# A change to a kernel

A Trainium2 kernel in raw Bass. Each change is traced through the code before it is run; then its result is given, and at the end why.

## The inputs

From the reference program:

~~~python
kernel_name = 'mk_gnn_preln_d2_gnn_r32_77c346'
~~~

The reference program's inputs, by name, type and shape:

~~~text
x: float32 [3125, 160]
src: int32 [53125]
dst: int32 [53125]
edge_attr_4: float32 [53125, 4]
edge_attr_64: float32 [53125, 64]
node_vec1: float32 [3125, 1]
L0_gnn_lin1_ws: float32 [64, 64]
L0_gnn_lin1_wv: float32 [32, 32]
L0_gnn_fc_w1: float32 [64, 64]
L0_gnn_fc_w2: float32 [64, 224]
L0_gnn_sc_ws: float32 [64, 96]
L0_gnn_sc_wv: float32 [32, 32]
L0_gnn_lin2_ws: float32 [96, 96]
L0_gnn_lin2_wv: float32 [128, 32]
L1_gnn_wm000: float32 [64, 1, 64]
L1_gnn_wm011: float32 [64, 1, 32]
L1_gnn_wm101: float32 [32, 1, 32]
L1_gnn_wm110: float32 [32, 1, 64]
L1_gnn_lm0: float32 [64, 64]
L1_gnn_lm1: float32 [32, 32]
L1_gnn_wu000: float32 [64, 64, 64]
L1_gnn_wu011: float32 [64, 32, 32]
L1_gnn_wu101: float32 [32, 64, 32]
L1_gnn_wu110: float32 [32, 32, 64]
L1_gnn_lu0: float32 [64, 64]
L1_gnn_lu1: float32 [32, 32]
~~~

## The kernel

This version passes the check below. Parts that the changes do not touch are left out, as marked.

~~~python
import concourse.bass as bass
from concourse import mybir
from contextlib import ExitStack
P = 128
N_NODES, N_EDGES = 3125, 53125
S_CH, V_CH = 64, 32
D = S_CH + 3 * V_CH
NODE_TILES = 2 * (-(-N_NODES // (2 * P)))
N_PAD = NODE_TILES * P
EDGE_TILES = 8
ITEM = EDGE_TILES * P
ITEMS = -(-N_EDGES // ITEM)
assert ITEMS % 2 == 0 and NODE_TILES % 2 == 0
E_PAD = (ITEMS + 1) * ITEM
V3 = 3 * V_CH
FC = 64
W_COLS = 2 * S_CH + 3 * V_CH
AGG = (S_CH + V_CH) + 3 * (S_CH + V_CH + 2 * V_CH)
GROUP = S_CH + 3 * V_CH
T1_COLS = 2 * D + V_CH + V3
MSG = D + V_CH
TABLES = 4
TRASH = N_PAD
T_PAD = N_PAD + P
EPS = 1e-5
def weights_into(w):
    r = lambda n: float(n) ** -0.5
    f96 = r(S_CH + V_CH)
    return [
        (w["lin1s"][:, :], r(S_CH)), (w["lin1v"][:, :], r(V_CH)), (w["fc2"][:, :], r(FC)),
        (w["scs"][:, :], r(S_CH)), (w["scv"][:, :], r(V_CH)),
        (w["l2s"][0:S_CH, :], r(96) / 4), (w["l2s"][S_CH:96, :], r(96) * r(3) / 4),
        (w["l2v"][0:96, :], r(128) / 4), (w["l2v"][96:128, :], r(128) * r(2) / 4),
        (w["r1s"][:, 0:64], f96), (w["r1s"][:, 64:128], r(S_CH)), (w["r1s"][:, 128:160], f96),
        (w["r1v"][:, 0:V3], f96), (w["r1v"][:, V3:2 * V3], r(V_CH)),
        (w["wa"][S_CH:96, :], f96 * r(3)),
        (w["u000"][:, :], r(5120)), (w["u110"][:, :], r(5120) * r(3)),
        (w["u011"][:, :], r(4096)), (w["u101"][:, :], r(4096)),
        (w["lu0"][:, :], r(S_CH)), (w["lu1"][:, :], r(V_CH)),
    ]
def build(nc, x_in, a_in, dst_in, dstrow_in, src_in, srcrow_in, ea_in, es_in, ident_in, iota_in,
# ... lines 42 to 44 left out
    ALU, ACT, AX = mybir.AluOpType, mybir.ActivationFunctionType, mybir.AxisListType
    ds = bass.ds
    UN = NODE_TILES // 2
    ctx = ExitStack()
    with ctx:
        def sb(name, shape, dt=f32):
            return ctx.enter_context(nc.sbuf_tensor(name, shape, dt))
        def sem(name):
            return ctx.enter_context(nc.semaphore(name))
        def two(name):
            return [sem(f"{name}{s}") for s in range(2)]
        h0_tab = nc.dram_tensor("h0_tab", [N_PAD, D], f32, kind="Internal").ap()
        agg0 = nc.dram_tensor("agg0", [N_PAD, AGG], f32, kind="Internal").ap()
        t1_tab = nc.dram_tensor("t1_tab", [N_PAD, T1_COLS], f32, kind="Internal").ap()
        agg1 = [nc.dram_tensor(f"agg1_{k}", [T_PAD, MSG], f32, kind="Internal").ap() for k in range(TABLES)]
        ident = sb("ident", [P, P])
        iota = sb("iota", [P, P])
        cols = sb("cols", [P, 4])
        win = sb("win", [P, NODE_TILES + 1])
        ones = sb("ones", [P, P])
        zero = sb("zero", [P, (T_PAD // P) * MSG // 2])
        w = {"lin1s": sb("w_lin1s", [64, 64]), "lin1v": sb("w_lin1v", [96, 96]),
             "fc1": sb("w_fc1", [64, 64]), "fc2": sb("w_fc2", [64, W_COLS]),
             "scs": sb("w_scs", [64, 96]), "scv": sb("w_scv", [96, 96]),
             "l2s": sb("w_l2s", [96, 96]), "l2v": sb("w_l2v", [128, 32]),
# ... lines 70 to 73 left out
        X = sb("X", [P, NODE_TILES * D])
# ... lines 75 to 91 left out
        hs = sb("hs", [P, 2, D])
        hts = sb("hts", [64, 2, P])
        htv = sb("htv", [96, 2, P])
        h0s = sb("h0s", [P, 2, D])
        aggt = sb("aggt", [P, 2, AGG])
        crs = sb("crs", [P, 2, 3, V_CH])
        midts = sb("midts", [96, 2, P])
        midtv = sb("midtv", [P, 2, 3 * P])
        sig = sb("sig", [P, 2, 96])
# ... lines 101 to 112 left out
        def carve(*shapes):
            at, views = 0, []
            for shape in shapes:
                n = 1
                for d in shape[1:]:
                    n *= d
                v = arena[0:shape[0], at:at + n]
                names = "abcd"[:len(shape) - 1]
                views.append(v.rearrange(f"p ({' '.join(names)}) -> p {' '.join(names)}",
                                         **dict(zip(names, shape[1:]))) if len(names) > 1 else v)
                at += n
            assert at <= 14336
            return views
        srci = sb("srci", [P, 2, EDGE_TILES], i32)
        ea = sb("ea", [P, 2, EDGE_TILES, 4])
        est, hid, gath, sel, xw, aggs = carve(
            [64, 2, ITEM], [64, 2, ITEM], [P, 2, EDGE_TILES, D], [P, 2, 4, P], [P, 2, 2 * S_CH + 3 * V3],
            [P, 2, AGG])
        rel = sb("rel", [P, 2, EDGE_TILES])
        dstrow, srcrow, t1w, pick, same, msg, tz, tx, outm = carve(
# ... lines 133 to 145 left out
        PS = ctx.enter_context(nc.psum_tensor("PS", [P, 8, 512], f32))
        loaded = sem("loaded")
        loaded_bd = sem("loaded_bd")
        zeroed = sem("zeroed")
        scaled = sem("scaled")
        cleared = sem("cleared")
        setup = sem("setup")
        base_mm = sem("base_mm")
        far_mm = sem("far_mm")
        flag_ready = sem("flag_ready")
# ... lines 156 to 159 left out
        n0_h, n0_tr, n0_cp, n0_mm, n0_out = (sem(f"n0_{k}") for k in ("h", "tr", "cp", "mm", "out"))
        n0_stored = two("n0_stored")
        l0_loaded = two("l0_loaded")
        gathered = [[sem(f"gathered{s}_{j}") for j in range(EDGE_TILES)] for s in range(2)]
        rel_ready = sem("rel_ready")
        hid_mm, hid_ready, w_done, x_ready, scat_done, agg_evac = (
            sem(k) for k in ("hid_mm", "hid_ready", "w_done", "x_ready", "scat_done", "agg_evac"))
# ... lines 167 to 169 left out
        n1_h, n1_crs, n1_mid, n1_tr, n1_cp, n1_mm, n1_sig, n1_g, n1_x = (
            sem(f"n1_{k}") for k in ("h", "crs", "mid", "tr", "cp", "mm", "sig", "g", "x"))
# ... lines 172 to 187 left out
                                     "g", "r", "yt", "y"))
        stored = two("stored")
        CREDITS = [(n0_tr, 2), (n0_cp, 2), (n0_mm, 2), (n0_out, 2),
                   (hid_mm, 4), (hid_ready, 2), (w_done, 16), (x_ready, 16), (scat_done, 2), (agg_evac, 2),
                   (n1_tr, 2), (n1_cp, 2), (n1_mm, 2), (n1_g, 2), (n1_x, 2),
                   (n1b_tr, 2), (n1b_cp, 2), (n1b_mm, 2), (n1b_out, 2),
                   (gath_mm, 8), (msg_ready, 8), (ded_done, 8), (out_ready, 2), (idx_ready, 2),
# ... lines 195 to 197 left out
        def settle(eng):
            eng.nop(nofuse=True)
        def v3(ap):
            return ap.rearrange("p (c k) -> p k c", k=3)
        def by3(ap):
            return ap.rearrange("p (k c) -> p k c", k=3)
        def items(eng, body, general):
            if not general:
                with eng.Fori(0, ITEMS // 2) as u:
                    for s in range(2):
                        body(u, s, 2 * u + s, None)
            else:
                with eng.Fori(0, ITEMS) as i:
                    with eng.Fori(0, NODE_TILES // 2) as q:
                        for s in range(2):
                            body(i * (NODE_TILES // 2) + q, s, i, 2 * q + s)
        def uses(general):
            return ITEMS * NODE_TILES if general else ITEMS
        def by_input(eng, part):
            eng.wait_ge(flag_ready, 1)
            bad = eng.value_load(flag[0:1, 0:1], min_val=0, max_val=E_PAD)
            with eng.If(bad < 1):
                part(False)
            with eng.Else():
                part(True)
        @block.sync
        def _(sp):
            for sm, n in CREDITS:
                sp.sem_inc(sm, n)
            loads = [
                (X[:, :].rearrange("p (t d) -> p t d", d=D), x_in.rearrange("(t p) d -> p t d", p=P)),
                (attr[:, :], a_in), (dsti[:, :], dst_in), (ident[:, :], ident_in), (iota[:, :], iota_in),
                (cols[:, :], cols_in), (win[:, :], win_in),
                (w["lin1s"][:, :], lin1_ws), (w["fc1"][:, :], fc_w1),
                (w["fc2"][:, 0:64], fc_w2[:, 64:128]), (w["fc2"][:, 64:128], fc_w2[:, 0:64]),
                (w["fc2"][:, 128:W_COLS], fc_w2[:, 128:W_COLS]),
                (w["scs"][:, :], sc_ws), (w["l2s"][:, :], lin2_ws), (w["l2v"][:, :], lin2_wv),
                (w["r1s"][:, 0:64], wm000.rearrange("u o w -> u (o w)")), (w["r1s"][:, 64:128], lm0),
                (w["r1s"][:, 128:160], wm011.rearrange("u o w -> u (o w)")),
# ... lines 237 to 252 left out
            for name, c0, src in blocks:
                for k in range(3):
                    sp.dma_start(w[name][32 * k:32 * k + 32, c0 + 32 * k:c0 + 32 * k + 32], src)\
                        .then_inc(loaded_bd, 16)
            for table, width in [(agg0, NODE_TILES * AGG // 6)] + [(a, T_PAD // P * MSG // 2) for a in agg1]:
                flat = table.rearrange("(p r) c -> p (r c)", p=P)
                for c in range(0, flat.shape[1], width):
                    sp.dma_start(flat[:, c:c + width], zero[:, 0:width]).then_inc(cleared, 16)
            with sp.Fori(0, UN) as u:
                for s in range(2):
                    t = 2 * u + s
                    sp.wait_ge(n0_out, t + 3)
                    sp.dma_start(h0_tab[ds(t * P, P), :], h0s[:, s, :]).then_inc(n0_stored[s], 16)
            def load0(u, s, item, window):
                n = 2 * u + s
                sp.wait_ge(x_ready, 8 * n + 8)
                sp.wait_ge(hid_mm, 2 * n + 2)
                sp.dma_start(srci[:, s, :], src_in[ds(item, 1), :, :].rearrange("i p j -> (i p) j"))\
                    .then_inc(l0_loaded[s], 16)
                sp.dma_start(ea[:, s, :, :].rearrange("p j c -> p (j c)"),
                             ea_in[ds(item, 1), :, :].rearrange("i p j -> (i p) j")).then_inc(l0_loaded[s], 16)
                sp.dma_start(est[:, s, :], es_in[ds(item, 1), :, :].rearrange("i p j -> (i p) j"))\
                    .then_inc(l0_loaded[s], 16)
            def layer0(general):
                items(sp, load0, general)
                load0(uses(general) // 2, 0, ITEMS, None)
# ... lines 279 to 309 left out
            def layer1(general):
                items(sp, load1, general)
                load1(uses(general) // 2, 0, ITEMS, 0 if general else None)
            by_input(sp, layer1)
            sp.wait_ge(l1_done, 1)
            with sp.Fori(0, UN) as u:
                for s in range(2):
                    t = 2 * u + s
                    sp.wait_ge(n2a_tr, t + 1)
                    for k in range(TABLES):
                        sp.dma_start(tabs[:, s, k, :], agg1[k][ds(t * P, P), :]).then_inc(n2_loaded[s], 16)
            with sp.Fori(0, UN) as u:
                for s in range(2):
# ... lines 323 to 328 left out
        def _(pool):
            pool.memset(zero[:, :], 0.0).then_inc(zeroed, 1)
            for s in range(2):
                pool.wait_ge(n0_stored[s], 16 * UN)
            pool.wait_ge(cleared, 16 * N_CLEAR)
            def gather0(u, s):
                n = 2 * u + s
                pool.wait_ge(l0_loaded[s], 48 * (u + 1))
                for j in range(EDGE_TILES):
                    pool.wait_ge(x_ready, 8 * n + j + 1)
                    settle(pool)
                    pool.indirect_dma_start(
                        out=gath[:, s, j, :], out_offset=None, in_=h0_tab,
                        in_offset=bass.IndirectOffsetOnAxis(ap=srci[:, s, j:j + 1], axis=0),
                    ).then_inc(gathered[s][j], 16)
            def item0(u, s, item, window):
                n = 2 * u + s
                gather0(u + s, 1 - s)
                if window is None:
                    base = pool.value_load(dsti[0:1, ds(item * EDGE_TILES, 1)], min_val=0, max_val=N_NODES)
                else:
                    base = window * P
                pool.wait_ge(agg_evac, n + 3)
                pool.wait_ge(agg_added[1 - s], 16 * (u + s))
                pool.dma_start(agg0[ds(base, P), :], aggs[:, s, :], accum_op=ALU.add).then_inc(agg_added[s], 16)
            def layer0(general):
                gather0(0, 0)
                items(pool, item0, general)
                for s in range(2):
                    pool.wait_ge(agg_added[s], 8 * uses(general))
                for j in range(EDGE_TILES):
                    pool.wait_ge(gathered[0][j], 8 * uses(general) + 16)
                pool.sem_inc(l0_done, 1)
            by_input(pool, layer0)
# ... lines 363 to 376 left out
                        in_=outm[:, s, j, :], in_offset=None, compute_op=ALU.add,
                    ).then_inc(scattered[k][s], 16)
            def layer1(general):
                items(pool, item1, general)
                for k in range(TABLES):
                    for s in range(2):
                        pool.wait_ge(scattered[k][s], 16 * uses(general))
                pool.sem_inc(l1_done, 1)
# ... lines 385 to 402 left out
        def _(act):
            def normed(x_tiles, layer, t, s):
                act.activation(hs[:, s, 0:S_CH], x_tiles[:, ds(t * D, S_CH)], ACT.Relu,
                               scale=rstd[layer][:, ds(t, 1)], bias=shift[layer][:, ds(t, 1)])
                return act.activation(by3(hs[:, s, S_CH:D]), v3(x_tiles[:, ds(t * D + S_CH, V3)]), ACT.Relu,
                                      scale=rstd[layer][:, ds(t, 1)], bias=shift[layer][:, ds(t, 1)])
            act.wait_ge(loaded, 16 * N_LOADS)
            act.wait_ge(eps_ready, 1)
            act.activation(std[:, :], vareps[:, :], ACT.Sqrt).then_inc(std_ready, 1)
            act.wait_ge(norm_ready, 1)
            with act.Fori(0, UN) as u:
                for s in range(2):
                    t = 2 * u + s
                    act.wait_ge(n0_tr, t + 1)
                    normed(X, 0, t, s).then_inc(n0_h, 1)
                    act.wait_ge(n0_mm, t + 3)
                    act.wait_ge(n0_stored[s], 16 * u)
                    act.activation(h0s[:, s, :], PS[:, 2 + s, 0:D], ACT.Copy,
                                   scale=attr[:, ds(t, 1)]).then_inc(n0_out, 1)
            def silu(u, s):
                n = 2 * u + s
                act.wait_ge(w_done, 8 * n + 8)
                for h in range(2):
                    act.wait_ge(hid_mm, 2 * n + h + 5)
                    act.activation(hid[:, s, h * 512:(h + 1) * 512], PS[0:64, 2 + h, :], ACT.Silu,
                                   scale=float(FC) ** -0.5).then_inc(hid_ready, 1)
            def item0(u, s, item, window):
                n = 2 * u + s
                silu(u + s, 1 - s)
                act.wait_ge(scat_done, 8 * n + 10)
                act.wait_ge(agg_added[s], 16 * u)
                ba, bb = 4 + 2 * s, 5 + 2 * s
                groups = aggs[:, s, 96:AGG].rearrange("p (k g) -> p k g", k=3)
                act.activation(aggs[:, s, 0:64], PS[:, ba, 0:64], ACT.Copy)
                act.activation(aggs[:, s, 64:96], PS[:, ba, 352:384], ACT.Copy)
                act.activation(groups[:, :, 0:64], by3(PS[:, ba, 160:352]), ACT.Copy)
                act.activation(groups[:, :, 64:96], by3(PS[:, ba, 64:160]), ACT.Copy)
                act.activation(groups[:, :, 96:160], by3(PS[:, bb, 0:192]), ACT.Copy).then_inc(agg_evac, 1)
            def layer0(general):
                silu(0, 0)
                items(act, item0, general)
# ... lines 444 to 471 left out
            def vcopy(u, s, m):
                q = m % 2
                pair = 8 * u + 4 * s + m
                act.wait_ge(gath_mm, pair + 9)
                act.wait_ge(ded_done, pair + 7)
                act.activation(msg[:, q, :, 0:D], PS[:, 2 * q:2 * q + 2, D:2 * D], ACT.Copy).then_inc(v_ready, 1)
# ... lines 478 to 491 left out
            def layer1(general):
                vcopy(0, 0, 0)
                items(act, item1, general)
# ... lines 495 to 501 left out
            def head(t, s):
                act.wait_ge(n2_y, t + 1)
                act.activation(a_s[:, s, :], A1[:, ds(t * D, D)], ACT.Copy)
                normed(X1, 1, t, s).then_inc(n2_h, 1)
# ... lines 506 to 516 left out
        def _(dve):
            steps = [0]
            def step(ins):
                steps[0] += 1
                ins.then_inc(setup, 1)
                dve.wait_ge(setup, steps[0])
            def tile_stats(x_tiles, t, s, counted):
                settle(dve)
                dve.bn_stats(bn6[:, s, :], x_tiles[:, ds(t * D, D)]).then_inc(counted, 1)
                dve.wait_ge(counted, 3 * t + 1)
                settle(dve)
                dve.bn_aggr(bn2[:, s, :], bn6[:, s, :]).then_inc(counted, 1)
                dve.wait_ge(counted, 3 * t + 2)
                dve.tensor_copy(moments[:, ds(t, 1), :].rearrange("p o m -> p (o m)"), bn2[:, s, :])\
                    .then_inc(counted, 1)
# ... lines 532 to 553 left out
                dve.memset(shift[l][:, NODE_TILES:], 0.0)
            step(dve.memset(ones[:, :], 1.0))
            dve.wait_ge(loaded, 16 * N_LOADS)
            dve.wait_ge(loaded_bd, 16 * 15)
            for ap, factor in weights_into(w):
                last = dve.tensor_scalar(ap, ap, factor, None, ALU.mult)
            last.then_inc(scaled, 1)
            step(dve.tensor_copy(dstf[:, :], dsti[:, :]))
            dve.sem_inc(base_mm, 1)
# ... lines 563 to 575 left out
            with dve.Fori(0, UN) as u:
                for s in range(2):
                    t = 2 * u + s
                    dve.wait_ge(n0_tr, t + 3)
                    dve.wait_ge(n0_mm, t + 1)
                    dve.tensor_copy(hts[:, s, :], PS[0:64, s, 0:128])
                    dve.tensor_copy(htv[:, s, :], PS[0:96, s, 128:256]).then_inc(n0_cp, 1)
            def item0(u, s, item, window):
                n = 2 * u + s
                dve.wait_ge(l0_loaded[s], 48 * (u + 1))
                base = basef[:, ds(item, 1)] if window is None else win[:, ds(window, 1)]
                dve.tensor_scalar(rel[:, s, :], dstf[:, ds(item * EDGE_TILES, EDGE_TILES)], base, None,
                                  ALU.subtract).then_inc(rel_ready, 1)
                dve.wait_ge(rel_ready, n + 1)
                for j in range(EDGE_TILES):
                    b = j % 2
                    tile = 8 * n + j
                    dve.wait_ge(scat_done, tile + 1)
                    for k in range(4):
                        dve.tensor_scalar(sel[:, b, k, :], iota[:, :], rel[:, s, j:j + 1], ea[:, s, j, k:k + 1],
                                          ALU.is_equal, ALU.mult)
                    dve.wait_ge(w_done, tile + 17)
                    dve.wait_ge(gathered[s][j], 16 * (u + 1))
                    dve.tensor_tensor(xw[:, b, 0:128].rearrange("p (i c) -> p i c", i=2),
                                      PS[:, b, 0:128].rearrange("p (i c) -> p i c", i=2),
                                      gath[:, s, j, 0:64].unsqueeze(1).to_broadcast([P, 2, 64]), ALU.mult)
                    dve.tensor_tensor(xw[:, b, 128:].rearrange("p (i k c) -> p i k c", i=3, k=3),
                                      PS[:, b, 128:224].rearrange("p (i c) -> p i c", i=3).unsqueeze(2)
                                      .to_broadcast([P, 3, 3, 32]),
                                      by3(gath[:, s, j, 64:160]).unsqueeze(1).to_broadcast([P, 3, 3, 32]),
                                      ALU.mult).then_inc(x_ready, 1)
            by_input(dve, lambda general: items(dve, item0, general))
            dve.wait_ge(l0_done, 1)
            with dve.Fori(0, UN) as u:
                for s in range(2):
                    t = 2 * u + s
                    dve.wait_ge(n1_loaded[s], 16 * (u + 1))
                    q = lambda g, i: aggt[:, s, 96 + GROUP * g + 96 + 32 * i:96 + GROUP * g + 128 + 32 * i]
                    dve.tensor_tensor(crs[:, s, 0, :], q(2, 1), q(1, 1), ALU.subtract)
                    dve.tensor_tensor(crs[:, s, 1, :], q(0, 1), q(2, 0), ALU.subtract)
                    dve.tensor_tensor(crs[:, s, 2, :], q(1, 0), q(0, 0), ALU.subtract).then_inc(n1_crs, 1)
                    dve.wait_ge(n1_crs, t + 1)
                    dve.tensor_copy(aggt[:, s, 96:AGG].rearrange("p (k g) -> p k g", k=3)[:, :, 96:128],
                                    crs[:, s, :, :]).then_inc(n1_mid, 1)
                    dve.wait_ge(n1_tr, t + 3)
                    dve.wait_ge(n1_mm, t + 1)
                    dve.tensor_copy(hts[:, s, :], PS[0:64, s, 0:128])
# ... lines 623 to 660 left out
            def indices(u, s):
                n = 2 * u + s
                dve.wait_ge(rank_mm, n + 1)
                for k in range(TABLES):
                    dve.wait_ge(scattered[k][s], 32 * u)
                dve.tensor_scalar(again[:, :], PS[:, 6, 8 * s:8 * s + 8], cols[:, 2:3], 2.5, ALU.mult, ALU.is_gt)
                dve.tensor_scalar(away[:, :], srcf[:, s, :], -1.0, cols[:, 3:4], ALU.mult, ALU.add)\
                    .then_inc(idx_step, 1)
                dve.wait_ge(idx_step, 2 * n + 1)
                dve.tensor_tensor(moved[:, :], again[:, :], away[:, :], ALU.mult).then_inc(idx_step, 1)
                dve.wait_ge(idx_step, 2 * n + 2)
                dve.tensor_tensor(scidx[:, s, :], moved[:, :], srcf[:, s, :], ALU.add).then_inc(idx_ready, 1)
# ... lines 673 to 698 left out
            def prepare_next(u, s, item, window):
                if window is None:
                    prepare(u + s, 1 - s, item + 1, None)
                elif s == 0:
                    prepare(u, 1, item, window + 1)
                else:
                    prepare(u + 1, 0, item, window + 1)
            def layer1(general):
                prepare(0, 0, 0, 0 if general else None)
                indices(0, 0)
                items(dve, item1, general)
# ... lines 710 to 725 left out
            def copies(t, s):
                dve.wait_ge(n2_tr, t + 1)
                dve.tensor_copy(hts[:, s, :], PS[0:64, 0, 0:128])
                dve.tensor_copy(htv[:, s, :], PS[0:96, 0, 128:256])
                dve.tensor_copy(ats[:, s, :], PS[0:64, 0, 256:384]).then_inc(n2_cp, 1)
            def times(out_ap, banks, by):
                return dve.tensor_tensor(
                    out_ap.rearrange("p k (i w) -> p k i w", w=32),
                    banks.rearrange("p b (i w) -> p (b i) w", w=32).unsqueeze(1).to_broadcast([P, 3, 32, 32]),
                    by3(by).unsqueeze(3).to_broadcast([P, 3, 32, 32]), ALU.mult)
# ... lines 736 to 766 left out
        def _(pe):
            def mm(o, l, r, start=True, stop=True):
                return pe.matmul(o, l, r, start=start, stop=stop, skip_group_check=True)
            def turn(o, src):
                return pe.transpose(o, src, ident[:, :])
# ... lines 772 to 780 left out
            with pe.Fori(0, UN) as u:
                for s in range(2):
# ... lines 783 to 785 left out
                    turn(PS[0:96, s, 128:256], hs[:, s, 64:160])
                    turn(PS[0:64, s, 0:128], hs[:, s, 0:64]).then_inc(n0_tr, 1)
                    pe.wait_ge(n0_cp, t + 3)
                    pe.wait_ge(n0_out, t + 1)
                    mm(PS[:, 2 + s, 0:64], hts[:, s, :], w["lin1s"][:, :])
                    mm(PS[:, 2 + s, 64:160], htv[:, s, :], w["lin1v"][:, :]).then_inc(n0_mm, 1)
            def hidden(u, s):
                n = 2 * u + s
                pe.wait_ge(l0_loaded[s], 48 * (u + 1))
                for h in range(2):
                    pe.wait_ge(hid_ready, 2 * n + h + 1)
                    settle(pe)
                    mm(PS[0:64, 2 + h, :], w["fc1"][:, :], est[:, s, h * 512:(h + 1) * 512]).then_inc(hid_mm, 1)
            def radial(u, s, j):
                n = 2 * u + s
                pe.wait_ge(x_ready, 8 * n + j + 15)
                if j % 4 == 0:
                    pe.wait_ge(hid_ready, 2 * n + j // 4 + 3)
                mm(PS[:, j % 2, 0:W_COLS], hid[:, s, j * P:(j + 1) * P], w["fc2"][:, :]).then_inc(w_done, 1)
            def item0(u, s, item, window):
                n = 2 * u + s
                ba, bb = 4 + 2 * s, 5 + 2 * s
                for j in range(EDGE_TILES):
                    b = j % 2
                    first, last = j == 0, j == EDGE_TILES - 1
                    if first:
                        pe.wait_ge(agg_evac, n + 1)
                    pe.wait_ge(x_ready, 8 * n + j + 17)
                    mm(PS[:, ba, 0:160], sel[:, b, 0, :], xw[:, b, 64:224], first, last)
                    for k in range(3):
                        o = sel[:, b, 1 + k, :]
                        mm(PS[:, ba, 160 + 64 * k:224 + 64 * k], o, xw[:, b, 0:64], False, last)
                        mm(PS[:, ba, 352:384], o, xw[:, b, 224 + 32 * k:256 + 32 * k], False, last)
                        f = xw[:, b, 320:416].rearrange("p (j c) -> p j c", j=3)
                        f = (f[:, 1:3, :], f[:, 0:3:2, :], f[:, 0:2, :])[k]
                        done = mm(PS[:, bb, 64 * k:64 * k + 64].rearrange("p (j c) -> p j c", j=2), o, f,
                                  first and k == 0, last)
                    done.then_inc(scat_done, 1)
                    if j < 6:
                        radial(u, s, j + 2)
                    else:
                        radial(u + s, 1 - s, j - 6)
                    if j == 3:
                        hidden(u + s, 1 - s)
            def layer0(general):
                hidden(0, 0)
                radial(0, 0, 0)
                radial(0, 0, 1)
                items(pe, item0, general)
            by_input(pe, layer0)
            pe.wait_ge(l0_done, 1)
            with pe.Fori(0, UN) as u:
                for s in range(2):
                    t = 2 * u + s
                    pe.wait_ge(n1_h, t + 1)
                    pe.wait_ge(n1_mid, t + 1)
                    pe.wait_ge(n1_cp, t + 1)
                    turn(PS[0:96, s, 128:256], hs[:, s, 64:160])
                    turn(PS[0:64, s, 0:128], hs[:, s, 0:64])
                    turn(PS[0:96, s, 256:384], aggt[:, s, 0:96])
                    for k in range(3):
                        last = turn(PS[:, 2 + s, P * k:P * k + P], aggt[:, s, 96 + GROUP * k:96 + GROUP * k + P])
                    last.then_inc(n1_tr, 1)
                    pe.wait_ge(n1_cp, t + 3)
                    pe.wait_ge(n1_g, t + 1)
# ... lines 851 to 854 left out
                    for k in range(3):
                        last = mm(o[:, 96 + 32 * k:128 + 32 * k], midtv[:, s, P * k:P * k + P], w["l2v"][:, :],
                                  False, True)
                    last.then_inc(n1_mm, 1)
            with pe.Fori(0, UN) as u:
                for s in range(2):
# ... lines 861 to 869 left out
            def pickup(u, s, m):
                pair = 8 * u + 4 * s + m
                q = m % 2
                if m == 0:
                    pe.wait_ge(l1_loaded[s], 80 * (u + 1))
                    pe.wait_ge(pick_ready, 2 * u + s + 1)
                pe.wait_ge(msg_ready, pair + 7)
                for i in range(2):
                    j = 2 * m + i
                    last = mm(PS[:, 2 * q + i, 0:T1_COLS], pick[:, s, j * P:(j + 1) * P], t1w[:, s, :])
                last.then_inc(gath_mm, 1)
            def rank(u, s):
                n = 2 * u + s
                pe.wait_ge(pick_ready, n + 1)
                pe.wait_ge(idx_ready, n + 1)
                for j in range(EDGE_TILES):
                    last = mm(PS[:, 6, 8 * s + j:8 * s + j + 1], same[:, s, j * P:(j + 1) * P], cols[:, 1:2])
                last.then_inc(rank_mm, 1)
# ... lines 888 to 903 left out
            def layer1(general):
                rank(0, 0)
                pickup(0, 0, 0)
                items(pe, item1, general)
# ... lines 908 to 918 left out
            def head(t, s):
                pe.wait_ge(n2_h, t + 1)
                pe.wait_ge(n2_cp, t + 1)
                turn(PS[0:96, 0, 128:256], hs[:, s, 64:160])
                turn(PS[0:64, 0, 0:128], hs[:, s, 0:64])
                turn(PS[0:64, 0, 256:384], a_s[:, s, 0:64]).then_inc(n2_tr, 1)
            def tables(t, s):
                pe.wait_ge(n2_cp, t + 2)
                for i, (l, r) in enumerate(((hts, "u011"), (ats, "u101"))):
                    pe.wait_ge(n2_p, 2 * t + i + 1)
                    for h in range(2):
                        last = mm(PS[:, 1 + 2 * i + h, :], l[:, s, :], w[r][:, 512 * h:512 * (h + 1)])
                    last.then_inc(n2_t, 1)
            def turn4(t, e):
                c, h = divmod(e, 2)
                if h == 0 and c < 4:
                    pe.wait_ge(n2_z, 4 * t + c + 1)
                if h == 0 and c == 4:
                    pe.wait_ge(n2_g, 5 * t + 5)
                pe.wait_ge(n2_ev, 10 * t + e + 1)
                z = zout[:, c % 2, :] if c < 4 else gz[:, 0, :]
                for i in range(4):
                    last = turn(PS[:, 5 + h, P * i:P * i + P], z[:, 512 * h + P * i:512 * h + P * i + P])
                last.then_inc(n2_half, 1)
            def main4(t, e):
                pe.wait_ge(n2_ev, 10 * t + e + 3)
                wt, b0 = ("u000", 4 * e) if e < 8 else ("u110", 4 * (e - 8))
                for i in range(4):
                    last = mm(PS[:, 7, 0:64], zt[:, e % 2, P * i:P * i + P],
                              w[wt][:, 64 * (b0 + i):64 * (b0 + i + 1)], False, e == 9 and i == 3)
                last.then_inc(n2_main, 1)
            head(0, 0)
            tables(0, 0)
            with pe.Fori(0, UN) as u:
                for s in range(2):
# ... lines 954 to 963 left out
                    for i in range(32):
                        last = mm(by3(PS[:, 7, 64:160]), ident[:, :], prod[:, :, 32 * i:32 * i + 32], False, i == 31)
                    last.then_inc(n2_id, 1)
                    head(t + 1, 1 - s)
                    turn4(t, 8)
                    turn4(t, 9)
                    main4(t, 8)
                    main4(t, 9)
                    tables(t + 1, 1 - s)
N_LOADS = 25
N_CLEAR = 6 + 2 * TABLES
def kernel(**inputs):
    import numpy as np
    import concourse.bacc as bacc
    from concourse.bass_utils import run_bass_kernel_spmd
    src, dst = np.asarray(inputs["src"]), np.asarray(inputs["dst"])
    x, attr = np.asarray(inputs["x"]), np.asarray(inputs["node_vec1"])
    ea, es = np.asarray(inputs["edge_attr_4"]), np.asarray(inputs["edge_attr_64"])
    def padded(a, n, value=0):
        return np.concatenate([a, np.full((n - a.shape[0],) + a.shape[1:], value, a.dtype)])
    src, dst = padded(src, E_PAD, N_NODES), padded(dst, E_PAD, N_NODES)
    ea, es = padded(ea, E_PAD), padded(es, E_PAD)
    n = ITEMS + 1
    p = np.arange(P)
    cols = np.stack([p, 2.0 ** (64 - p), 2.0 ** (p - 64), TRASH + p], 1).astype(np.float32)
    arrays = {
        "x_in": padded(x, N_PAD),
        "a_in": padded(attr, N_PAD).reshape(NODE_TILES, P).T,
        "dst_in": dst.reshape(n * EDGE_TILES, P).T,
        "dstrow_in": dst.reshape(n, ITEM),
        "src_in": src.reshape(n, EDGE_TILES, P).transpose(0, 2, 1),
        "srcrow_in": src.reshape(n, ITEM),
        "ea_in": ea.reshape(n, EDGE_TILES, P, 4).transpose(0, 2, 1, 3).reshape(n, P, EDGE_TILES * 4),
        "es_in": es.reshape(n, ITEM, es.shape[1]).transpose(0, 2, 1),
        "ident_in": np.eye(P, dtype=np.float32),
        "iota_in": np.tile(p.astype(np.float32), (P, 1)),
        "cols_in": cols,
        "win_in": np.tile(np.append(P * np.arange(NODE_TILES), 0).astype(np.float32), (P, 1)),
    }
    for name in ("L0_gnn_lin1_ws", "L0_gnn_lin1_wv", "L0_gnn_fc_w1", "L0_gnn_fc_w2", "L0_gnn_sc_ws", "L0_gnn_sc_wv",
                 "L0_gnn_lin2_ws", "L0_gnn_lin2_wv", "L1_gnn_wm000", "L1_gnn_wm011", "L1_gnn_wm101",
                 "L1_gnn_wm110", "L1_gnn_lm0", "L1_gnn_lm1", "L1_gnn_wu000", "L1_gnn_wu011", "L1_gnn_wu101",
                 "L1_gnn_wu110", "L1_gnn_lu0", "L1_gnn_lu1"):
        arrays[name] = np.asarray(inputs[name])
    arrays = {k: np.ascontiguousarray(v) for k, v in arrays.items()}
    nc = bacc.Bacc("TRN2", target_bir_lowering=False, num_devices=1)
    args = [nc.dram_tensor(k, v.shape, mybir.dt.from_np(v.dtype), kind="ExternalInput").ap()
            for k, v in arrays.items()]
    out = nc.dram_tensor("out", (N_PAD, D), mybir.dt.float32, kind="ExternalOutput").ap()
    build(nc, *args, out)
    r = run_bass_kernel_spmd(nc, [arrays], core_ids=[0])
    return r.results[0]["out"][:N_NODES]
~~~

## The check

Each version is built for the chip and then run in the instruction-level simulator with its race detector on. The run must end, and the outputs must be finite and agree with the reference within bounds. A version can fail by a data race, a semaphore race, a deadlock, NaN or inf, wrong values, a read of memory that it has not written, or a refusal by the build. The simulator fills memory that was never written with NaN and refuses most reads of bytes that still belong to an earlier tile. The race detector takes semaphore waits and drains, with what follows from them, as order. Queue order serves between TensorE's matmuls and transposes, except in the row-tile case below; on another engine it does not order a compute instruction's write after an earlier compute instruction's read, whatever the distance. It also counts as data races, when nothing orders them, two engines on one PSUM bank and 32-partition quadrant, reads included; two matmuls from different row tiles of one tiling mode into one bank and quadrant; and two Pool instructions in which different Q7 cores both read or both write the same 16 partitions, the cores being counted from each operand's start partition. A wait on an engine's compute instruction covers its earlier compute instructions. Most reads of SBUF or PSUM bytes last written under another tensor's name are refused, padding included.

## Change 1, to the kernel above

~~~diff
--- before.py
+++ after.py
@@ -14,8 +14,11 @@
 E_PAD = (ITEMS + 1) * ITEM
 V3 = 3 * V_CH
 FC = 64
-W_COLS = 2 * S_CH + 3 * V_CH
-AGG = (S_CH + V_CH) + 3 * (S_CH + V_CH + 2 * V_CH)
+W_COLS = 2 * S_CH + 4 * V_CH
+H0 = D + 2 * V_CH
+X_STEP = 2 * S_CH + 4 * 3 * V_CH
+AGG = S_CH + 3 * V_CH + 3 * (S_CH + V_CH + 2 * V_CH)
+G0 = S_CH + 3 * V_CH
 GROUP = S_CH + 3 * V_CH
 T1_COLS = 2 * D + V_CH + V3
 MSG = D + V_CH
@@ -53,7 +56,7 @@
             return ctx.enter_context(nc.semaphore(name))
         def two(name):
             return [sem(f"{name}{s}") for s in range(2)]
-        h0_tab = nc.dram_tensor("h0_tab", [N_PAD, D], f32, kind="Internal").ap()
+        h0_tab = nc.dram_tensor("h0_tab", [N_PAD, H0], f32, kind="Internal").ap()
         agg0 = nc.dram_tensor("agg0", [N_PAD, AGG], f32, kind="Internal").ap()
         t1_tab = nc.dram_tensor("t1_tab", [N_PAD, T1_COLS], f32, kind="Internal").ap()
         agg1 = [nc.dram_tensor(f"agg1_{k}", [T_PAD, MSG], f32, kind="Internal").ap() for k in range(TABLES)]
@@ -63,7 +66,7 @@
         win = sb("win", [P, NODE_TILES + 1])
         ones = sb("ones", [P, P])
         zero = sb("zero", [P, (T_PAD // P) * MSG // 2])
-        w = {"lin1s": sb("w_lin1s", [64, 64]), "lin1v": sb("w_lin1v", [96, 96]),
+        w = {"lin1s": sb("w_lin1s", [64, 64]), "lin1v": sb("w_lin1v", [96, 160]),
              "fc1": sb("w_fc1", [64, 64]), "fc2": sb("w_fc2", [64, W_COLS]),
              "scs": sb("w_scs", [64, 96]), "scv": sb("w_scv", [96, 96]),
              "l2s": sb("w_l2s", [96, 96]), "l2v": sb("w_l2v", [128, 32]),
@@ -92,9 +95,9 @@
         hs = sb("hs", [P, 2, D])
         hts = sb("hts", [64, 2, P])
         htv = sb("htv", [96, 2, P])
-        h0s = sb("h0s", [P, 2, D])
+        h0s = sb("h0s", [P, 2, H0])
         aggt = sb("aggt", [P, 2, AGG])
-        crs = sb("crs", [P, 2, 3, V_CH])
+        crs = sb("crs", [P, 2, 4, V_CH])
         midts = sb("midts", [96, 2, P])
         midtv = sb("midtv", [P, 2, 3 * P])
         sig = sb("sig", [P, 2, 96])
@@ -126,7 +129,7 @@
         srci = sb("srci", [P, 2, EDGE_TILES], i32)
         ea = sb("ea", [P, 2, EDGE_TILES, 4])
         est, hid, gath, sel, xw, aggs = carve(
-            [64, 2, ITEM], [64, 2, ITEM], [P, 2, EDGE_TILES, D], [P, 2, 4, P], [P, 2, 2 * S_CH + 3 * V3],
+            [64, 2, ITEM], [64, 2, ITEM], [P, 2, EDGE_TILES, H0], [P, 4, 4, P], [P, 5 * X_STEP],
             [P, 2, AGG])
         rel = sb("rel", [P, 2, EDGE_TILES])
         dstrow, srcrow, t1w, pick, same, msg, tz, tx, outm = carve(
@@ -149,6 +152,7 @@
         zeroed = sem("zeroed")
         scaled = sem("scaled")
         cleared = sem("cleared")
+        cleared1 = sem("cleared1")
         setup = sem("setup")
         base_mm = sem("base_mm")
         far_mm = sem("far_mm")
@@ -188,7 +192,7 @@
                                      "g", "r", "yt", "y"))
         stored = two("stored")
         CREDITS = [(n0_tr, 2), (n0_cp, 2), (n0_mm, 2), (n0_out, 2),
-                   (hid_mm, 4), (hid_ready, 2), (w_done, 16), (x_ready, 16), (scat_done, 2), (agg_evac, 2),
+                   (hid_mm, 4), (hid_ready, 2), (w_done, 16), (x_ready, 16), (scat_done, 4), (agg_evac, 2),
                    (n1_tr, 2), (n1_cp, 2), (n1_mm, 2), (n1_g, 2), (n1_x, 2),
                    (n1b_tr, 2), (n1b_cp, 2), (n1b_mm, 2), (n1b_out, 2),
                    (gath_mm, 8), (msg_ready, 8), (ded_done, 8), (out_ready, 2), (idx_ready, 2),
@@ -201,6 +205,12 @@
             return ap.rearrange("p (c k) -> p k c", k=3)
         def by3(ap):
             return ap.rearrange("p (k c) -> p k c", k=3)
+        def sliding(ap):
+            part, k, c = ap.ap
+            return bass.AP(ap.tensor, ap.offset, [list(part), list(k), list(k), list(c)])
+        def radials(b):
+            return PS[:, b // 2, W_COLS * (b % 2):W_COLS * (b % 2 + 1)]
+        SUM_K = 320
         def items(eng, body, general):
             if not general:
                 with eng.Fori(0, ITEMS // 2) as u:
@@ -230,7 +240,7 @@
                 (cols[:, :], cols_in), (win[:, :], win_in),
                 (w["lin1s"][:, :], lin1_ws), (w["fc1"][:, :], fc_w1),
                 (w["fc2"][:, 0:64], fc_w2[:, 64:128]), (w["fc2"][:, 64:128], fc_w2[:, 0:64]),
-                (w["fc2"][:, 128:W_COLS], fc_w2[:, 128:W_COLS]),
+                (w["fc2"][:, 128:224], fc_w2[:, 128:224]), (w["fc2"][:, 224:256], fc_w2[:, 192:224]),
                 (w["scs"][:, :], sc_ws), (w["l2s"][:, :], lin2_ws), (w["l2v"][:, :], lin2_wv),
                 (w["r1s"][:, 0:64], wm000.rearrange("u o w -> u (o w)")), (w["r1s"][:, 64:128], lm0),
                 (w["r1s"][:, 128:160], wm011.rearrange("u o w -> u (o w)")),
@@ -254,15 +264,21 @@
                 for k in range(3):
                     sp.dma_start(w[name][32 * k:32 * k + 32, c0 + 32 * k:c0 + 32 * k + 32], src)\
                         .then_inc(loaded_bd, 16)
-            for table, width in [(agg0, NODE_TILES * AGG // 6)] + [(a, T_PAD // P * MSG // 2) for a in agg1]:
+            for k in range(2):
+                sp.dma_start(w["lin1v"][32 * k:32 * k + 32, V3 + 32 * k:V3 + 32 * k + 32], lin1_wv)\
+                    .then_inc(loaded_bd, 16)
+            def clear(table, width, signal):
                 flat = table.rearrange("(p r) c -> p (r c)", p=P)
                 for c in range(0, flat.shape[1], width):
-                    sp.dma_start(flat[:, c:c + width], zero[:, 0:width]).then_inc(cleared, 16)
+                    sp.dma_start(flat[:, c:c + width], zero[:, 0:width]).then_inc(signal, 16)
+            clear(agg0, NODE_TILES * AGG // 8, cleared)
             with sp.Fori(0, UN) as u:
                 for s in range(2):
                     t = 2 * u + s
                     sp.wait_ge(n0_out, t + 3)
                     sp.dma_start(h0_tab[ds(t * P, P), :], h0s[:, s, :]).then_inc(n0_stored[s], 16)
+            for table in agg1:
+                clear(table, T_PAD // P * MSG // 2, cleared1)
             def load0(u, s, item, window):
                 n = 2 * u + s
                 sp.wait_ge(x_ready, 8 * n + 8)
@@ -330,7 +346,6 @@
             pool.memset(zero[:, :], 0.0).then_inc(zeroed, 1)
             for s in range(2):
                 pool.wait_ge(n0_stored[s], 16 * UN)
-            pool.wait_ge(cleared, 16 * N_CLEAR)
             def gather0(u, s):
                 n = 2 * u + s
                 pool.wait_ge(l0_loaded[s], 48 * (u + 1))
@@ -353,6 +368,7 @@
                 pool.dma_start(agg0[ds(base, P), :], aggs[:, s, :], accum_op=ALU.add).then_inc(agg_added[s], 16)
             def layer0(general):
                 gather0(0, 0)
+                pool.wait_ge(cleared, 16 * N_CLEAR)
                 items(pool, item0, general)
                 for s in range(2):
                     pool.wait_ge(agg_added[s], 8 * uses(general))
@@ -377,6 +393,7 @@
                         in_=outm[:, s, j, :], in_offset=None, compute_op=ALU.add,
                     ).then_inc(scattered[k][s], 16)
             def layer1(general):
+                pool.wait_ge(cleared1, 32 * TABLES)
                 items(pool, item1, general)
                 for k in range(TABLES):
                     for s in range(2):
@@ -417,7 +434,7 @@
                     normed(X, 0, t, s).then_inc(n0_h, 1)
                     act.wait_ge(n0_mm, t + 3)
                     act.wait_ge(n0_stored[s], 16 * u)
-                    act.activation(h0s[:, s, :], PS[:, 2 + s, 0:D], ACT.Copy,
+                    act.activation(h0s[:, s, :], PS[:, 2 + s, 0:H0], ACT.Copy,
                                    scale=attr[:, ds(t, 1)]).then_inc(n0_out, 1)
             def silu(u, s):
                 n = 2 * u + s
@@ -429,15 +446,16 @@
             def item0(u, s, item, window):
                 n = 2 * u + s
                 silu(u + s, 1 - s)
-                act.wait_ge(scat_done, 8 * n + 10)
+                act.wait_ge(scat_done, 8 * n + 12)
                 act.wait_ge(agg_added[s], 16 * u)
-                ba, bb = 4 + 2 * s, 5 + 2 * s
-                groups = aggs[:, s, 96:AGG].rearrange("p (k g) -> p k g", k=3)
-                act.activation(aggs[:, s, 0:64], PS[:, ba, 0:64], ACT.Copy)
-                act.activation(aggs[:, s, 64:96], PS[:, ba, 352:384], ACT.Copy)
-                act.activation(groups[:, :, 0:64], by3(PS[:, ba, 160:352]), ACT.Copy)
-                act.activation(groups[:, :, 64:96], by3(PS[:, ba, 64:160]), ACT.Copy)
-                act.activation(groups[:, :, 96:160], by3(PS[:, bb, 0:192]), ACT.Copy).then_inc(agg_evac, 1)
+                sums = PS[:, 4 + 2 * s:6 + 2 * s, :].rearrange("p b c -> p (b c)")
+                parts = sums[:, SUM_K:SUM_K + 3 * 192].rearrange("p (k g) -> p k g", k=3)
+                groups = aggs[:, s, G0:AGG].rearrange("p (k g) -> p k g", k=3)
+                act.activation(aggs[:, s, 0:64], sums[:, 0:64], ACT.Copy)
+                act.activation(by3(aggs[:, s, 64:G0]), parts[:, :, 96:128], ACT.Copy)
+                act.activation(groups[:, :, 0:64], parts[:, :, 0:64], ACT.Copy)
+                act.activation(groups[:, :, 64:96], by3(sums[:, 64:160]), ACT.Copy)
+                act.activation(groups[:, :, 96:160], parts[:, :, 128:192], ACT.Copy).then_inc(agg_evac, 1)
             def layer0(general):
                 silu(0, 0)
                 items(act, item0, general)
@@ -554,7 +572,7 @@
                 dve.memset(shift[l][:, NODE_TILES:], 0.0)
             step(dve.memset(ones[:, :], 1.0))
             dve.wait_ge(loaded, 16 * N_LOADS)
-            dve.wait_ge(loaded_bd, 16 * 15)
+            dve.wait_ge(loaded_bd, 16 * 17)
             for ap, factor in weights_into(w):
                 last = dve.tensor_scalar(ap, ap, factor, None, ALU.mult)
             last.then_inc(scaled, 1)
@@ -588,7 +606,8 @@
                                   ALU.subtract).then_inc(rel_ready, 1)
                 dve.wait_ge(rel_ready, n + 1)
                 for j in range(EDGE_TILES):
-                    b = j % 2
+                    b = j % 4
+                    x = b * X_STEP
                     tile = 8 * n + j
                     dve.wait_ge(scat_done, tile + 1)
                     for k in range(4):
@@ -596,27 +615,32 @@
                                           ALU.is_equal, ALU.mult)
                     dve.wait_ge(w_done, tile + 17)
                     dve.wait_ge(gathered[s][j], 16 * (u + 1))
-                    dve.tensor_tensor(xw[:, b, 0:128].rearrange("p (i c) -> p i c", i=2),
-                                      PS[:, b, 0:128].rearrange("p (i c) -> p i c", i=2),
+                    wt = radials(b)
+                    dve.tensor_tensor(xw[:, x:x + 128].rearrange("p (i c) -> p i c", i=2),
+                                      wt[:, 0:128].rearrange("p (i c) -> p i c", i=2),
                                       gath[:, s, j, 0:64].unsqueeze(1).to_broadcast([P, 2, 64]), ALU.mult)
-                    dve.tensor_tensor(xw[:, b, 128:].rearrange("p (i k c) -> p i k c", i=3, k=3),
-                                      PS[:, b, 128:224].rearrange("p (i c) -> p i c", i=3).unsqueeze(2)
-                                      .to_broadcast([P, 3, 3, 32]),
-                                      by3(gath[:, s, j, 64:160]).unsqueeze(1).to_broadcast([P, 3, 3, 32]),
-                                      ALU.mult).then_inc(x_ready, 1)
+                    dve.tensor_tensor(by3(xw[:, x + 128:x + 224]),
+                                      wt[:, 128:160].unsqueeze(1).to_broadcast([P, 3, V_CH]),
+                                      by3(gath[:, s, j, 64:160]), ALU.mult)
+                    dve.tensor_tensor(xw[:, x + 224:x + X_STEP].rearrange("p (k m c) -> p k m c", k=3, m=3),
+                                      wt[:, 160:256].rearrange("p (m c) -> p m c", m=3).unsqueeze(1)
+                                      .to_broadcast([P, 3, 3, V_CH]),
+                                      sliding(by3(gath[:, s, j, 64:160])), ALU.mult).then_inc(x_ready, 1)
             by_input(dve, lambda general: items(dve, item0, general))
             dve.wait_ge(l0_done, 1)
             with dve.Fori(0, UN) as u:
                 for s in range(2):
                     t = 2 * u + s
                     dve.wait_ge(n1_loaded[s], 16 * (u + 1))
-                    q = lambda g, i: aggt[:, s, 96 + GROUP * g + 96 + 32 * i:96 + GROUP * g + 128 + 32 * i]
-                    dve.tensor_tensor(crs[:, s, 0, :], q(2, 1), q(1, 1), ALU.subtract)
-                    dve.tensor_tensor(crs[:, s, 1, :], q(0, 1), q(2, 0), ALU.subtract)
-                    dve.tensor_tensor(crs[:, s, 2, :], q(1, 0), q(0, 0), ALU.subtract).then_inc(n1_crs, 1)
+                    q = lambda g, i: aggt[:, s, G0 + GROUP * g + 96 + 32 * i:G0 + GROUP * g + 128 + 32 * i]
+                    for k in range(3):
+                        dve.tensor_tensor(crs[:, s, k, :], q((k + 2) % 3, 1), q((k + 1) % 3, 0), ALU.subtract)
+                    dve.tensor_reduce(crs[:, s, 3, :], aggt[:, s, 64:G0].rearrange("p (k c) -> p c k", k=3),
+                                      AX.X, ALU.add).then_inc(n1_crs, 1)
                     dve.wait_ge(n1_crs, t + 1)
-                    dve.tensor_copy(aggt[:, s, 96:AGG].rearrange("p (k g) -> p k g", k=3)[:, :, 96:128],
-                                    crs[:, s, :, :]).then_inc(n1_mid, 1)
+                    dve.tensor_copy(aggt[:, s, 64:96], crs[:, s, 3, :])
+                    dve.tensor_copy(aggt[:, s, G0:AGG].rearrange("p (k g) -> p k g", k=3)[:, :, 96:128],
+                                    crs[:, s, 0:3, :]).then_inc(n1_mid, 1)
                     dve.wait_ge(n1_tr, t + 3)
                     dve.wait_ge(n1_mm, t + 1)
                     dve.tensor_copy(hts[:, s, :], PS[0:64, s, 0:128])
@@ -788,7 +812,7 @@
                     pe.wait_ge(n0_cp, t + 3)
                     pe.wait_ge(n0_out, t + 1)
                     mm(PS[:, 2 + s, 0:64], hts[:, s, :], w["lin1s"][:, :])
-                    mm(PS[:, 2 + s, 64:160], htv[:, s, :], w["lin1v"][:, :]).then_inc(n0_mm, 1)
+                    mm(PS[:, 2 + s, 64:H0], htv[:, s, :], w["lin1v"][:, :]).then_inc(n0_mm, 1)
             def hidden(u, s):
                 n = 2 * u + s
                 pe.wait_ge(l0_loaded[s], 48 * (u + 1))
@@ -798,39 +822,37 @@
                     mm(PS[0:64, 2 + h, :], w["fc1"][:, :], est[:, s, h * 512:(h + 1) * 512]).then_inc(hid_mm, 1)
             def radial(u, s, j):
                 n = 2 * u + s
-                pe.wait_ge(x_ready, 8 * n + j + 15)
+                pe.wait_ge(x_ready, 8 * n + j + 13)
                 if j % 4 == 0:
                     pe.wait_ge(hid_ready, 2 * n + j // 4 + 3)
-                mm(PS[:, j % 2, 0:W_COLS], hid[:, s, j * P:(j + 1) * P], w["fc2"][:, :]).then_inc(w_done, 1)
+                mm(radials(j % 4), hid[:, s, j * P:(j + 1) * P], w["fc2"][:, :]).then_inc(w_done, 1)
             def item0(u, s, item, window):
                 n = 2 * u + s
-                ba, bb = 4 + 2 * s, 5 + 2 * s
+                sums = PS[:, 4 + 2 * s:6 + 2 * s, :].rearrange("p b c -> p (b c)")
                 for j in range(EDGE_TILES):
-                    b = j % 2
+                    b = j % 4
+                    x = b * X_STEP
                     first, last = j == 0, j == EDGE_TILES - 1
                     if first:
                         pe.wait_ge(agg_evac, n + 1)
                     pe.wait_ge(x_ready, 8 * n + j + 17)
-                    mm(PS[:, ba, 0:160], sel[:, b, 0, :], xw[:, b, 64:224], first, last)
+                    mm(sums[:, 0:160], sel[:, b, 0, :], xw[:, x + 64:x + 224], first, last)
                     for k in range(3):
-                        o = sel[:, b, 1 + k, :]
-                        mm(PS[:, ba, 160 + 64 * k:224 + 64 * k], o, xw[:, b, 0:64], False, last)
-                        mm(PS[:, ba, 352:384], o, xw[:, b, 224 + 32 * k:256 + 32 * k], False, last)
-                        f = xw[:, b, 320:416].rearrange("p (j c) -> p j c", j=3)
-                        f = (f[:, 1:3, :], f[:, 0:3:2, :], f[:, 0:2, :])[k]
-                        done = mm(PS[:, bb, 64 * k:64 * k + 64].rearrange("p (j c) -> p j c", j=2), o, f,
-                                  first and k == 0, last)
+                        to = 224 + 96 * k
+                        done = mm(sums[:, SUM_K + 192 * k:SUM_K + 192 * k + 192], sel[:, b, 1 + k, :],
+                                  xw[:, x:x + 2 * to].rearrange("p (g c) -> p g c", g=2)[:, :, 0:96],
+                                  first and k == 1, last)
                     done.then_inc(scat_done, 1)
-                    if j < 6:
-                        radial(u, s, j + 2)
+                    if j < 4:
+                        radial(u, s, j + 4)
                     else:
-                        radial(u + s, 1 - s, j - 6)
-                    if j == 3:
+                        radial(u + s, 1 - s, j - 4)
+                    if j == 2:
                         hidden(u + s, 1 - s)
             def layer0(general):
                 hidden(0, 0)
-                radial(0, 0, 0)
-                radial(0, 0, 1)
+                for j in range(4):
+                    radial(0, 0, j)
                 items(pe, item0, general)
             by_input(pe, layer0)
             pe.wait_ge(l0_done, 1)
@@ -844,7 +866,7 @@
                     turn(PS[0:64, s, 0:128], hs[:, s, 0:64])
                     turn(PS[0:96, s, 256:384], aggt[:, s, 0:96])
                     for k in range(3):
-                        last = turn(PS[:, 2 + s, P * k:P * k + P], aggt[:, s, 96 + GROUP * k:96 + GROUP * k + P])
+                        last = turn(PS[:, 2 + s, P * k:P * k + P], aggt[:, s, G0 + GROUP * k:G0 + GROUP * k + P])
                     last.then_inc(n1_tr, 1)
                     pe.wait_ge(n1_cp, t + 3)
                     pe.wait_ge(n1_g, t + 1)
@@ -970,8 +992,8 @@
                     main4(t, 8)
                     main4(t, 9)
                     tables(t + 1, 1 - s)
-N_LOADS = 25
-N_CLEAR = 6 + 2 * TABLES
+N_LOADS = 26
+N_CLEAR = 8
 def kernel(**inputs):
     import numpy as np
     import concourse.bacc as bacc
~~~

### Trace

1. The hunks, in order.
- Constants: `W_COLS` 256, `H0` 224, `X_STEP` 512, `AGG` 640, `G0` 160; `GROUP` stays 160.
- `h0_tab` rows and `h0s` widen to 224; `lin1v` to [96, 160]; `crs` to 4 slots.
- `carve`: `gath` rows 224, `sel` 4 slots, `xw` flat with 2560 columns.
- New semaphore `cleared1`; `scat_done` credit 4.
- Helpers `sliding`, `radials(b)` = `PS[:, b // 2, 256 * (b % 2):...]`, and `SUM_K` 320.
- SP: `fc2` load split, 2 more `lin1v` blocks, `clear` split between `cleared` and `cleared1`.
- Pool: the `cleared` wait moves after `gather0(0, 0)`; a `cleared1` wait opens `layer1`.
- ACT: `h0s` copy of 224 columns; `scat_done` wait `8n+12`; new evacuation views over banks 4+2s and 5+2s.
- DVE: `loaded_bd` 17 loads; `b = j % 4`; three products; new `crs` forms and a reduce.
- PE: wider `lin1v` matmul; `radial` waits `x_ready >= 8n+j+13`, writes `radials(j % 4)` and runs four tiles ahead; new scatter matmuls; `hidden` at j == 2; `G0` offsets.
- `N_LOADS` 26, `N_CLEAR` 8.

2. Arena. est 2048 + hid 2048 + gath 2·8·224 = 3584 + sel 4·4·128 = 2048 + xw 2560 + aggs 1280 = 13568 elements. Against `assert at <= 14336` that is 54272 of 57344 bytes, so it fits. The growth of `h0s`, `aggt`, `crs`, `lin1v` and `fc2` is about 2 KiB per partition; the full sum is not formable from the printed lines.

3. Counts. `NODE_TILES` = 26. The `agg0` flat row is 26·640 = 16640; width 2080 gives 8 DMAs = `N_CLEAR`. `zero` holds 27·192/2 = 2592 ≥ 2080 columns. Each `agg1` table takes 5184/2592 = 2 DMAs, so 4 tables give 128 = `32 * TABLES`. One more `loads` entry gives 26; two more blocks give 17. All match.

4. `lin1v` columns 96:160. The new DMAs write only two diagonal blocks. Who writes the off-diagonal ones? The memset of the block matrices and SP's wait on it lie in left-out lines; no finding is drawn. `weights_into` scales `w["lin1v"][:, :]`, the whole width. `PS[:, 2 + s, 64:H0]` is 160 columns in one bank and matches the moving operand.

5. Moved clears. The first `agg0` accumulate sits in Pool's `item0`, after `pool.wait_ge(cleared, 16 * N_CLEAR)`; `gather0` reads only `h0_tab`. The scatters into `agg1` follow `pool.wait_ge(cleared1, ...)`. The clears read `zero`, for which no later writer is printed. Both moves are ordered.

6. Matmul outputs and banks. `sums` is 1024 flat columns. k=0 writes 320:512 (first bank), k=1 writes 512:704 and k=2 writes 704:896 (second bank). None crosses a bank. `start` is set on `sums[:, 0:160]` at j=0 and on k=1 at j=0, the first matmul in each bank. k=0 and k=2 find cleared bits and overwrite, the idiom the Trainium skill, "PSUM — Partial Sum Buffer", gives for groups with disjoint columns. The moving view reaches `x + 2*to` = 1536 + 832 = 2368 ≤ 2560 for b=3, k=2, and reads only `x:x+96` and `x+to:x+to+96` ≤ x+512, all written by DVE for that tile.

7. `sliding` reads `gath` columns 64 + 32k + 32m + c, at most 223 < 224, within the gathered row. Its steps are 32 elements along the partition. Each DVE product has one PSUM input, `wt`.

8. `sel`/`xw` slot reuse. DVE waits `scat_done >= tile + 1`; with credit 4 that means tile−3 scatters done, i.e. tiles 0..tile−4, the last user of slot `tile % 4`. Tile 4 needs scatter 0 done. ACT's `8n + 12` is 4 + 8(n+1): all eight scatters of item n. Both close.

9. Radial slot reuse, same bytes. `radial(u, s, j)` with tile T = 8n+j waits `x_ready >= T + 13`; credit 16 means DVE has finished tiles 0..T−4. Tile T−4 read the same `radials(T % 4)`, so that overwrite is ordered. DVE's `w_done >= tile + 17` means radial `tile` is complete.

10. Radial slots, same bank. Does anything keep PE and DVE off one bank? `radials(0)` and `radials(1)` are both in bank 0; `radials(2)` and `radials(3)` both in bank 1. All span 128 partitions, so every quadrant.
- Prologue: radial 0 waits `x_ready >= 13` (met by credit) and `hid_ready >= 3`, writes bank 0 columns 0:256, and `w_done` becomes 17.
- Radial 1 waits `x_ready >= 14`, met by credit, and writes bank 0 columns 256:512; `w_done` would become 18.
- DVE tile 0 waits `scat_done >= 1`, `w_done >= 17` and `gathered[0][0] >= 16`, then reads `wt[:, 0:128]` in bank 0.
- Can `gathered` carry radial 1's completion? `gather0(0, 0)` waits on `n0_stored`, `l0_loaded[0]` and `x_ready >= 1` (credit). None follows from radial 1. `rel_ready` and `l0_loaded` do not either.
So PE's write for tile 1 and DVE's read for tile 0 touch bank 0 with no order either way. The same PSUM page states that two engines on one bank and quadrant collide even at disjoint columns, and the check counts this as a data race.

11. Middle and last trips. At n=0, j=0, PE waits `x_ready >= 17`, scatters tile 0, then issues radial 4 into bank 0 columns 0:256 with `x_ready >= 17` and ACT's `hid_ready >= 4`. DVE tile 1 needs `w_done >= 18` and `scat_done >= 2` (credit 4), so it reads bank 0 columns 256:512 unordered against radial 4. Likewise radial 6 against tile 3 in bank 1. At the last item, n=51, j=0, radial 412 meets tile 409 in bank 0. The conflict recurs on every item. In the earlier code the two slots had a bank each.

12. Deadlock around `hidden` at j == 2. `hidden(n+1)` needs `l0_loaded` for n+1; SP's `load0` for n+1 waits `x_ready >= 8n+16` (tiles through 8n−1) and `hid_mm >= 2n+4`, both met earlier. `silu(n+1)` waits `w_done >= 8n+16`, then `hid_mm` from j == 2. At j=4, `radial(n+1, 0)` waits `hid_ready >= 2n+5`, the first half of `silu(n+1)`. ACT reaches it after evacuating item n−1, which needs only earlier scatters. No cycle appears. `silu(n+1)` overwrites the `hid` slot of item n−1, whose radials are covered by `w_done >= 8n+16`.

13. DVE's `n1` stage, after `l0_done`. `crs` writes precede `dve.wait_ge(n1_crs, t + 1)`, which covers all four and orders the reduce's read of `aggt[64:160]` before the copy into `aggt[64:96]`. `n1_mid` on the last copy covers both copies. The last transpose reads to 160+320+128 = 608 ≤ 640. With group k holding parts m=1 and m=2 (components k+1, k+2), `q(k+2, 1) − q(k+1, 0)` takes component k+1 under edge weight k+2, minus component k+2 under weight k+1; for k=0 the old form `q(2,1) − q(1,1)` took the same pair.

14. Weighing. Space, counts, flags and waits close; the off-diagonal `lin1v` fill is unseen. The unordered PE write and DVE read on PSUM bank 0 exist on every schedule, starting with radial 1 against tile 0 in the first layer-0 item. The forecast is a data race from a PSUM bank conflict.

Verdict before the run: it fails with a data race (chance of passing: 4 in 100).

### Result

The version failed with a data race.

~~~text
PsumBankConflict: PSUM bank conflict (core 0): DVE READ(PS) and the earlier PE WRITE(PS) both use PSUM bank 0, partitions 0-31, and nothing orders them: the earlier instruction is PE instruction #110 and engine DVE is only synchronized with PE instructions through #109.
Prior Instruction I-3932 :  PE Matmult wait:S[x_ready]>=14 out=[dt.float32@PS_set+256:[[4096, 128], [1, 256]]] in=[dt.float32@w_fc2_set:[[256, 64], [1, 256]], dt.float32@arena_set+2176:[[14336, 64], [1, 128]]] start_tensor_calc=True stop_tensor_calc=True tile_size=(64, 128) tile_position=(0, 0)  update:S[w_done]++1
Current Instruction I-2545 : DVE TensorTensor wait:S[gathered0_0]>=R[DVE_tmp_2542] out=[dt.float32@arena_set+9728:[[14336, 128], [1, 128]]] in=[dt.float32@PS_set:[[4096, 128], [1, 128]], dt.float32@arena_set+4096:[[14336, 128], [0, 2], [1, 64]]] op=AluOpType.mult 
~~~

## Trying a fix

Step 10 found this fault. The PE write is instruction #110, radial 1, waiting `x_ready` >= 14 and writing at `PS_set+256`; the DVE product for tile 0 reads bank 0 synchronized only through #109. The repair must order whole bank pairs both ways, including step 11's radial 4 and radial 6.

~~~diff
--- before.py
+++ after.py
@@ -614,5 +614,5 @@
                         dve.tensor_scalar(sel[:, b, k, :], iota[:, :], rel[:, s, j:j + 1], ea[:, s, j, k:k + 1],
                                           ALU.is_equal, ALU.mult)
-                    dve.wait_ge(w_done, tile + 17)
+                    dve.wait_ge(w_done, tile + (18 - j % 2))
                     dve.wait_ge(gathered[s][j], 16 * (u + 1))
                     wt = radials(b)
@@ -823,5 +823,5 @@
             def radial(u, s, j):
                 n = 2 * u + s
-                pe.wait_ge(x_ready, 8 * n + j + 13)
+                pe.wait_ge(x_ready, 8 * n + (j + 14 - j % 2))
                 if j % 4 == 0:
                     pe.wait_ge(hid_ready, 2 * n + j // 4 + 3)
~~~

An even tile T now waits for radials T and T+1, and an even radial T waits for DVE tile T-3, so neither engine enters a bank while the other holds it. The prologue needs at most `x_ready` 16, met by credit. Radial T+4 needs DVE tile T+1, which needs only scatter T-3 and radials already issued, so no cycle forms. The left-out fill of `lin1v` and the values remain the main risk. Chance of passing: 85 in 100.

The patched version passed the check.

The pass confirms that the paired waits order each bank both ways, and that no deadlock or wrong value was hidden behind the conflict; the patched version was not run on a chip. It cures the fault, giving up the overlap of one slot's read with its neighbour's write. The forecast's "needs only scatter T-3 and radials already issued" is false: tile T+1 also waits for `gathered[s][j]`. Neither edit was tested alone.

## Why change 1 failed

The rule is in the Trainium skill, "PSUM — Partial Sum Buffer": two engines on one bank and quadrant must be ordered, disjoint columns included. The original kernel gave each slot its own bank, `PS[:, j % 2, 0:W_COLS]`, so per-tile waits were also per-bank waits.

A chip is harmed too whenever the accesses overlap in time: that page reports `PSUM_COLLISION`, status 1004 and wrong data for colliding reads.

The trace in hindsight. Step 10 decided it and named the reported pair. Step 11's later conflicts follow from the code but were not shown by the run, since the message reports only the first pair; in the patched version radial 4 waits for `x_ready >= 18` and radial 6 for 20. Step 12 is false where it says that evacuating item n−1 needs only earlier scatters: ACT also waits there for `agg_added[s]`, that is, for Pool's accumulate of item n−3, which is earlier work and closes no cycle. Step 4 left the off-diagonal `lin1v` fill to left-out lines, and step 2 could not form the SBUF total. The patch changes neither, so its pass closes both for the simulator and the build, and bears out step 13's arithmetic within the check's bounds; nothing follows for the chip.

To carry over. When a change packs two ring slots into one PSUM bank, recount the producer's and consumer's waits per bank and quadrant rather than per slot: each read by one engine must be ordered, before or after, against every write by the other engine into that bank and quadrant, whichever slot the write fills.
